# A change to a kernel

A Trainium2 kernel in raw Bass. Each change is traced through the code before it is run; then its result is given, and at the end why.

## The inputs

From the reference program:

~~~python
kernel_name = 'mk_adaln_attn_ffn_d2_seqx_r8_2a09cc'
~~~

The reference program's inputs, by name, type and shape:

~~~text
x: float32 [32, 32, 256]
itok_B_1_198: int32 [32]
itok_B_0_7: int32 [32]
cond_1: float32 [32, 1]
itok_Bx257_0_4111: int32 [32, 257]
itok_B_37_3939: int32 [32]
L0_cond_weights: float32 [200, 32, 32]
L0_attn_ln_g: float32 [256]
L0_attn_ln_b: float32 [256]
L0_attn_Wq: float32 [256, 256]
L0_attn_bq: float32 [256]
L0_attn_Wk: float32 [256, 256]
L0_attn_bk: float32 [256]
L0_attn_Wv: float32 [256, 256]
L0_attn_bv: float32 [256]
L0_attn_Wo: float32 [256, 256]
L0_attn_bo: float32 [256]
L0_cond2_Wg: float32 [256, 1024]
L0_cond2_Wu: float32 [256, 1024]
L0_cond2_Wd: float32 [1024, 256]
L0_cond2_Ag: float32 [8, 256, 16]
L0_cond2_Bg: float32 [8, 16, 1024]
L0_cond2_Au: float32 [8, 256, 16]
L0_cond2_Bu: float32 [8, 16, 1024]
L0_cond2_Ad: float32 [8, 1024, 16]
L0_cond2_Bd: float32 [8, 16, 256]
L0_ffn_w_gate: float32 [1024, 256]
L0_ffn_w_up: float32 [1024, 256]
L0_ffn_w_down: float32 [256, 1024]
L1_cond_Wq: float32 [256, 256]
L1_cond_Wk: float32 [256, 256]
L1_cond_Wv: float32 [256, 256]
L1_cond_Wo: float32 [256, 256]
L1_attn_Wq: float32 [256, 256]
L1_attn_Wk: float32 [256, 256]
L1_attn_Wv: float32 [256, 256]
L1_attn_Wo: float32 [256, 256]
L1_attn_bank_weights: float32 [16, 4]
L1_attn_memories: float32 [4, 16, 16, 16]
L1_attn_memory_norms: float32 [4, 16, 16]
L1_cond2_Wq: float32 [256, 256]
L1_cond2_Wk: float32 [128, 256]
L1_cond2_Wv: float32 [128, 256]
L1_cond2_Wo: float32 [256, 256]
L1_cond2_q_norm_scale: float32 [32]
L1_cond2_k_norm_scale: float32 [32]
L1_cond2_k_blocks: float32 [4112, 4, 16, 32]
L1_cond2_v_blocks: float32 [4112, 4, 16, 32]
L1_ffn_Wr: float32 [16, 256]
L1_ffn_bias: float32 [16]
L1_ffn_Wg: float32 [16, 256, 128]
L1_ffn_Wu: float32 [16, 256, 128]
L1_ffn_Wd: float32 [16, 128, 256]
L1_ffn_sWg: float32 [256, 128]
L1_ffn_sWu: float32 [256, 128]
L1_ffn_sWd: float32 [128, 256]
~~~

## The kernel

This version passes the check below. Parts that the changes do not touch are left out, as marked.

~~~python
import itertools
from contextlib import ExitStack
import numpy as np
import concourse.bass as bass
from concourse import mybir
F32 = mybir.dt.float32
F32R = mybir.dt.float32r
I32 = mybir.dt.int32
U32 = mybir.dt.uint32
ALU = mybir.AluOpType
ACT = mybir.ActivationFunctionType
AXX = mybir.AxisListType.X
# ... lines 13 to 16 left out
NT = T // P
# ... lines 18 to 82 left out
def layout(i):
# ... lines 84 to 87 left out
    f["mix_table"] = i["L0_cond_weights"].reshape(-1, 32)
# ... lines 89 to 161 left out
def program(nc, small_at, x_tok_d, x_feat_d, mix_table, small_d, ints_d, wA_d, wB_d, wF_d, wG_d, wL_d, wP_d,
# ... lines 163 to 167 left out
    with ExitStack() as ctx:
        sems = {}
        def sem(name):
            if name not in sems:
                sems[name] = ctx.enter_context(nc.semaphore(name))
            return sems[name]
# ... lines 174 to 208 left out
        mix_w = cut(work, 12288, 256).rearrange("p (g f) -> p g f", g=NT)
# ... lines 210 to 220 left out
        mix_rows = int_buf(NT)
# ... lines 222 to 262 left out
        class Attention:
# ... lines 264 to 273 left out
            def wait(self, engine, name, count):
                engine.wait_ge(self.s(name), count + (0 if self.biased else ATT_TOTAL[name]))
# ... lines 276 to 561 left out
        class Gated:
# ... lines 563 to 589 left out
            def count(self, name, n):
                for layer in self.earlier:
                    n += (4 if name in ("out", "x_hi", "x_lo") else
                          layer.n_splits if name in ("gu_hi", "gu_lo", "dn_hi", "dn_lo") else
                          0 if name in ("z_done", "z_ready", "z_hi", "z_lo", "zd_ready", "sum_done") else layer.n_units)
                return n
            def wait(self, engine, name, n):
                engine.wait_ge(self.s(name), self.count(name, n))
# ... lines 598 to 1525 left out
        def after(n, t=work, top=[r0 + 704]):
# ... lines 1527 to 1530 left out
        before = after(P)
# ... lines 1532 to 1537 left out
        rows_of = [rows_both[:, c] for c in range(2)]
# ... lines 1539 to 1723 left out
                done(tt(place[:, g], place[:, g], over, ALU.add))
                yield
            else:
                done(tt(second_delta, ahead[1], known, ALU.subtract))
                settled()
                done(tt(later, later, over_experts(second_delta), ALU.mult))
                settled()
                done(tt(place[:, g], place[:, g], later, ALU.add))
            settled()
            done(tt(own, place[:, g].unsqueeze(1).to_broadcast([P, 2, 4, NE]), pick[:, :, g], ALU.mult))
            yield
            settled()
            done(reduce(placef[:, :, g], own, AXX, ALU.add))
            yield
            settled()
            nc.vector.tensor_copy(placei[:, :, g], placef[:, :, g]).then_inc(sem("route_place"), 1)
            state["route_step"] = step[0]
        def route_vector(dve):
            for c in range(2):
                nc.vector.tensor_copy(rows_of[c][:, :, D + 1].bitcast(I32), token_id[:, c * NT:(c + 1) * NT])\
                    .then_inc(sem("route_step1"), 1)
            for c in range(2):
                nc.vector.tensor_tensor(rows_of[c][:, 0:4, D], rst[:, 0:4, c], rst[:, 0:4, 4], ALU.mult)\
                    .then_inc(sem("route_step1"), 1)
            for _ in state["first_half"]:
                pass
            for _ in route_half(dve, 1):
                pass
        def over_vector(dve):
            tt, ts = nc.vector.tensor_tensor, nc.vector.tensor_scalar
            step = [state["route_step"]]
            def link(ins):
                ins.then_inc(sem("route_step1"), 1)
                step[0] += 1
                dve.wait_ge(sem("route_step1"), step[0])
            by_tile = lambda a: a.unsqueeze(1).to_broadcast([P, NOVER, NE])
            number = ebase[:, 0:NOVER].unsqueeze(2).to_broadcast([P, NOVER, NE])
            link(tt(tiles[1], tiles[1], tiles[0], ALU.subtract))
            link(nc.vector.scalar_tensor_tensor(ahead[1], ahead[1], upto[0][:, NE - 1:NE], ahead[0], ALU.add, ALU.subtract))
            link(nc.vector.scalar_tensor_tensor(upto[1], tiles[1], float(P), ahead[1], ALU.mult, ALU.add))
            yield
            link(tt(over_oh, by_tile(ahead[0]), number, ALU.is_le))
            yield
            for edge, sign in ((upto[0], ALU.subtract), (ahead[1], ALU.add), (upto[1], ALU.subtract)):
                link(tt(over_b, by_tile(edge), number, ALU.is_le))
                link(tt(over_oh, over_oh, over_b, sign))
                yield
            link(tt(over_t, over_oh, by_tile(const("e16")), ALU.mult))
            yield
            link(nc.vector.tensor_reduce(jw, over_t, AXX, ALU.add))
            link(ts(jw, jw, float(P), const("slot_at"), ALU.mult, ALU.add))
            nc.vector.tensor_copy(over_w, jw).then_inc(sem("route_place"), 1)
        PIECES = (slice(0, 1), slice(1, 6), slice(6, NE), slice(NE, N_TILE))
        def tile_x(t):
            return x_tile[:, t, :]
        def tile_w(t):
            return w_low[:, t, :] if t < LOW else w_high[:, t - LOW, :] if t < NE else w_over[t - NE]
        def experts_tensor(pe):
            def turn(t):
                pe.wait_ge(sem(f"x_read{sum(t >= piece.start for piece in PIECES) - 1}"), 16)
                if t >= 2:
                    pe.wait_ge(sem("tile_x"), t - 1)
                for k in range(KC):
                    tr = nc.tensor.transpose(ps[:, 6 + t % 2, k * P:(k + 1) * P], tile_x(t)[:, k * P:(k + 1) * P], ident)
                tr.then_inc(sem("tile_turned"), 1)
            def gate_up(t):
                pe.wait_ge(sem("tile_x"), t + 1)
                if t >= NE:
                    pe.wait_ge(sem(f"w_over{(t - NE) % 3}"), 16 * ((t - NE) // 3 + 1))
                if t >= 2:
                    pe.wait_ge(sem("tile_h"), t - 1)
                for m in range(2):
                    for k in range(KC):
                        mm = nc.tensor.matmul(ps[:, t % 2, m * P:(m + 1) * P], tile_w(t)[:, (2 * m + k) * P:(2 * m + k + 1) * P],
                                              x_turned[:, t % 2, k * P:(k + 1) * P], start=(k == 0), stop=(k == KC - 1))
                mm.then_inc(sem("tile_gu"), 1)
            def down(t):
                pe.wait_ge(sem("tile_h"), t + 1)
                if t >= 2:
                    pe.wait_ge(sem("tile_y"), t - 1)
# ... lines 1804 to 1814 stand in the diff
                    down(t - 2)
            for q in range(4):
                pe.wait_ge(sem("chosen_sum"), q + 1)
                for k in range(KC):
                    for g in (2 * q, 2 * q + 1):
                        tr = nc.tensor.transpose(ps[:, 2 * q + k, (g % 2) * P:(g % 2 + 1) * P], chosen[:, g, 0, k * P:(k + 1) * P],
                                                 ident)
                tr.then_inc(sem("chosen_turned"), 1)
        def experts_vector(dve):
            def keep_x(t):
                dve.wait_ge(sem("tile_turned"), t + 1)
                if t >= 2:
                    dve.wait_ge(sem("tile_gu"), t - 1)
                nc.vector.tensor_copy(x_turned[:, t % 2, :], ps[:, 6 + t % 2, 0:D]).then_inc(sem("tile_x"), 1)
            def hidden(t):
                dve.wait_ge(sem("tile_act"), t + 1)
                if t >= 2:
                    dve.wait_ge(sem("tile_down"), t - 1)
                nc.vector.tensor_tensor(unit_h[:, t % 2, :], ps[:, t % 2, P:2 * P], unit[:, t % 2, :], ALU.mult)\
                    .then_inc(sem("tile_h"), 1)
            for t in range(N_TILE + 1):
                if t < N_TILE:
                    keep_x(t)
                if t >= 1:
                    hidden(t - 1)
            for q in range(5):
                if q < 4:
                    g = slice(2 * q, 2 * q + 2)
                    dve.wait_ge(sem(f"chosen{q}"), 16)
                    nc.vector.tensor_tensor(chosen[:, g, 0], chosen[:, g, 0], chosen[:, g, 1], ALU.add).then_inc(sem("chosen_sum"), 1)
                if q >= 1:
                    h = q - 1
                    dve.wait_ge(sem("chosen_turned"), h + 1)
                    to = xT[:, :, h * D:(h + 1) * D]
                    nc.vector.tensor_tensor(to, ps[:, 2 * h:2 * h + 2, 0:D], to, ALU.add).then_inc(sem("ffn_out"), 1)
        def experts_scalar(act):
            for t in range(N_TILE + 1):
                if t < N_TILE:
                    act.wait_ge(sem("tile_gu"), t + 1)
                    if t >= 2:
                        act.wait_ge(sem("tile_h"), t - 1)
                    nc.scalar.activation(unit[:, t % 2, :], ps[:, t % 2, 0:P], ACT.Silu).then_inc(sem("tile_act"), 1)
                if t >= 1:
                    u = t - 1
                    act.wait_ge(sem("tile_down"), u + 1)
                    if u == 0:
                        act.wait_ge(sem("sent"), 16 * 2 * NT)
                    if u >= 8 and u % 4 == 0:
                        act.wait_ge(sem(f"y_sent{u // 4 % 2}"), 64 * (u // 8))
                    nc.scalar.activation(y_tile[:, u % 8, :], ps[:, 4 + u % 2, 0:D], ACT.Copy, scale=tile_x(u)[:, D:D + 1])\
                        .then_inc(sem("tile_y"), 1)
        def send_half(pool, h):
            if h == 0:
                pool.wait_ge(sem("sorted_blank"), 16)
                pool.wait_ge(sem("route_step1"), 4)
            pool.wait_ge(sem("route_place"), h + 1)
            for b in (2 * h, 2 * h + 1):
                for c in range(2):
                    pool.wait_ge(sem("rows_kept"), 2 * b + c + 1)
                    for g in (2 * b, 2 * b + 1):
                        nc.gpsimd.indirect_dma_start(
                            sorted_d, bass.IndirectOffsetOnAxis(ap=placei[:, c, g:g + 1].bitcast(U32), axis=0),
                            rows_of[c][:, g, :], None).then_inc(sem("sent"), 16)
        def experts_gpsimd(pool):
            send = nc.gpsimd.indirect_dma_start
            by = lambda rows: bass.IndirectOffsetOnAxis(ap=rows.bitcast(U32), axis=0)
            for t in range(N_TILE):
                pool.wait_ge(sem("tile_y"), t + 1)
                send(chosen_d, by(tile_x(t)[:, D + 1:ROW]), y_tile[:, t % 8, :], None, bounds_check=2 * T - 1, oob_is_err=False)\
                    .then_inc(sem(f"y_sent{t // 4 % 2}"), 16)
        def route_exponents(act, h):
            g = slice(4 * h, 4 * h + 4)
            act.wait_ge(sem(f"route_step{h}"), ROUTE_SHIFTED[h])
            nc.scalar.activation(prb[:, g], prb[:, g], ACT.Exp).then_inc(sem("route_exp"), 1)
            nc.scalar.activation(rst[:, g, 0:2], rst[:, g, 0:2], ACT.Exp).then_inc(sem("route_exp"), 1)
        def keep_rows(act, b):
            act.wait_ge(sem("rows_made"), b + 1)
            for c in range(2):
                nc.scalar.activation(rows_of[c][:, 2 * b:2 * b + 2, 0:D],
                                     ps[:, ROW_BANK[b], :].rearrange("p (g f) -> p g f", g=2), ACT.Copy)\
                    .then_inc(sem("rows_kept"), 1)
        def route_scalar(act):
            keep_rows(act, 1)
            route_exponents(act, 1)
            keep_rows(act, 2)
            keep_rows(act, 3)
        att_a = Attention(xnT, 0, ("mix_out", 0), ("ld_wA", 16), True, xT)
        att_b = Attention(xT, 2048, ("ffn_out", 4), ("ld_late", 48), False, None)
        att_b.first_wait = fold_query
        att_b.beside_tensor = lambda pe, c: lin_query(pe, 0, c)
        att_b.beside_vector = lin_first_vector
        att_b.beside_scalar = lin_first_scalar
        def weights(base, *shapes):
            got = []
            for k, n in shapes:
                got.append(cut(wbig, base, k * n).rearrange("p (k n) -> p k n", k=k))
                base += k * n
            return got
        ag, au, wguA, wdA, bd = weights(0, (KC, P), (KC, P), (2 * KC + 2, HID), (HID // P, D + P), (1, D))
        wguB, wdB = weights(wF_d.shape[1], (2 * KC, HID), (HID // P, D))
        shared = w_high[:, NE - LOW, :]
        wguE, wdE = [shared[:, a:a + n * w].rearrange("p (k n) -> p k n", k=n) for a, n, w in ((0, 2 * KC, P), (2 * D, 1, D))]
        lora = {"first": [ag, au], "down_second": bd[:, 0, :]}
        state = {}
        def prep_vector(first):
            def run(dve, i):
                if "prep" not in state:
                    state["prep"] = prep_run(dve)
                state["prep"](PREP[first + i])
            return run
        def prep_tensor(pe, i):
            if i != SPREAD_UNIT:
                return
            pe.wait_ge(sem("prep_step"), N_SPREAD)
            nc.tensor.transpose(ps[:, 3, 0:B], krow[:, 0:P], ident[0:B, 0:B])
            nc.tensor.matmul(ps[:, 3, B:NGT], last32.rearrange("p q j -> p (q j)"), row("seqdiv"), start=True, stop=True)
            nc.tensor.matmul(ps[:, 3, 64:64 + 3 * B * NWR], row("ones"), spread.rearrange("p k b s -> p (k b s)"),
                             start=True, stop=True).then_inc(sem("prep_spread"), 1)
        def angles_scalar(act, i):
            if i != 15:
                return
            act.wait_ge(sem("prep_step"), N_PREP)
            nc.scalar.activation(sinb.rearrange("p g f -> p (g f)"), ang[:, :], ACT.Sin).then_inc(sem("rope_ready"), 1)
            nc.scalar.activation(cosb.rearrange("p g f -> p (g f)"), angc[:, :], ACT.Sin).then_inc(sem("rope_ready"), 1)
            lin_coef_scalar(act)
        def gather(dst, table, rows, bound=None):
            return nc.gpsimd.indirect_dma_start(
                dst, None, table, bass.IndirectOffsetOnAxis(ap=rows.bitcast(U32), axis=0),
                **({} if bound is None else {"bounds_check": bound, "oob_is_err": False}))
        def cached_rows(pool, i):
            if i == 0:
                pool.wait_ge(sem("ffn_z_done"), 4)
                pool.wait_ge(sem("prep_step"), N_SPREAD + 3)
            for t in range(i * B // UNITS, (i + 1) * B // UNITS):
                gather(kv[:, t, :], cache, key_rowi[:, t:t + 1]).then_inc(sem("cached"), 16)
        ffn_a = Gated([], xT, wguA, wdA, HID // P, ("att_out", 0), "ld_wF", ("att_pv_done", NT), ("att_pv_done", NT),
                      lora=lora, out_to=yT, extra_tensor=prep_tensor, extra_vector=prep_vector(0))
        ffn_b = Gated([ffn_a], yT, wguB, wdB, HID // P, ("ffn_out", 0), "ld_wG", ("ffn_up_done", 15), ("ffn_down_done", 15),
                      add=True, out_to=xT, extra_vector=prep_vector(UNITS), extra_scalar=angles_scalar, extra_gpsimd=cached_rows)
        ffn_a.following, ffn_b.early = ffn_b, 1
        moe = Gated([ffn_a, ffn_b], None, None, wdE, 1, None, "ld_wE", None, None)
        SHARED_BANK, SUM_BANK = ((7, LOGIT_BANK), (3, 2)), ((0, 1), (4, 5))
        def shared_tensor(pe):
            gu = shared_gu.rearrange("p (k m j) -> p k m j", k=KC, m=2)
            def gate_up(n):
                for m in range(2):
                    if SHARED_BANK[n][m] == LOGIT_BANK:
                        pe.wait_ge(sem("route_step1"), ROUTE_BIASED[1])
                    if SHARED_BANK[n][m] == 2:
                        pe.wait_ge(sem("route_place"), 2)
                    for k in range(KC):
                        mm = nc.tensor.matmul(ps[:, SHARED_BANK[n][m], :], gu[:, k, m, :], oT[:, k, n * HALF:(n + 1) * HALF],
                                              start=(k == 0), stop=(k == KC - 1))
                    mm.then_inc(sem("ffn_gate_done" if m == 0 else "ffn_up_done"), 1)
            def down(n):
                moe.wait(pe, "h_ready", n + 1)
                for oc in range(KC):
# ... lines 1972 to 1981 stand in the diff
            next(over)
            next(over)
            for n in range(2):
                moe.wait(dve, "up_done", n + 1)
                moe.wait(dve, "act_ready", n + 1)
                nc.vector.tensor_tensor(hid[:, n, :], ps[:, SHARED_BANK[n][1], :], gated[:, n, :], ALU.mult)\
                    .then_inc(sem("ffn_h_ready"), 1)
                next(over)
                next(over)
            for n in range(2):
                moe.wait(dve, "down_done", n + 1)
                for oc in range(KC):
                    to = xT[:, oc, n * HALF:(n + 1) * HALF]
                    nc.vector.tensor_tensor(to, ps[:, SUM_BANK[n][oc], :], to, ALU.add).then_inc(sem("ffn_out"), 1)
            for _ in over:
                pass
        def shared_scalar(act):
            for n in range(2):
                moe.wait(act, "gate_done", n + 1)
                nc.scalar.activation(gated[:, n, :], ps[:, SHARED_BANK[n][0], :], ACT.Silu).then_inc(sem("ffn_act_ready"), 1)
        block = ctx.enter_context(nc.Block())
        @block.sync
        def _(sp):
            sp.dma_start(ints[:, :], ints_d).then_inc(sem("ld_ints"), 16)
            sp.dma_start(x_tok.rearrange("p g f -> p (g f)"), x_tok_d).then_inc(sem("ld_x_tok"), 16)
            sp.dma_start(small[:, 0:n_early], small_d[:, 0:n_early]).then_inc(sem("ld_early"), 16)
            for pair in range(NT // 2):
                sp.wait_ge(sem(f"mix_gather{pair}"), 32)
                if pair == 1:
                    sp.dma_start(wmid[:, 0:2048], wA_d).then_inc(sem("ld_wA"), 16)
            sp.dma_start(small[:, n_early:], small_d[:, n_early:]).then_inc(sem("ld_small"), 16)
            sp.dma_start(xT.rearrange("p c t -> p (c t)"), x_feat_d).then_inc(sem("ld_x_feat"), 16)
            n = wF_d.shape[1]
            pieces = 3
            cuts = [n * i // pieces for i in range(pieces + 1)]
            for i in range(pieces):
                sp.wait_ge(sem("att_scores_done"), i + 1)
                sp.dma_start(wbig[:, cuts[i]:cuts[i + 1]], wF_d[:, cuts[i]:cuts[i + 1]]).then_inc(sem("ld_wF"), 16)
            sp.wait_ge(sem("att_scores_done"), 4)
            sp.dma_start(wbig[:, n:n + wG_d.shape[1]], wG_d).then_inc(sem("ld_wG"), 16)
            sp.dma_start(wmid[:, 2048:4096], wB_d).then_inc(sem("ld_late"), 16)
            sp.dma_start(wmid[:, 4096:4096 + wL_d.shape[1]], wL_d).then_inc(sem("ld_late"), 16)
            sp.dma_start(wrt[:, :], wR_d).then_inc(sem("ld_late"), 16)
            sp.wait_ge(sem("att_out"), ATT_TOTAL["out"])
            sp.dma_start(sorted_d.rearrange("(t p) f -> p t f", p=P),
                         blank.unsqueeze(1).to_broadcast([P, N_TILE, ROW])).then_inc(sem("sorted_blank"), 16)
            sp.wait_ge(sem("ffn_out"), 8)
            sp.dma_start(wpage, wP_d).then_inc(sem("ld_wP"), 16)
            sp.dma_start(shared_gu, wE_d[NE * P:(NE + 1) * P, 0:2 * D]).then_inc(sem("ld_wP"), 16)
            for n in range(2):
                sp.wait_ge(sem("page_rot"), n + 1)
                sp.wait_ge(sem("page_v_raw"), n + 1)
                sp.dma_start(new_kv[n * HALF:(n + 1) * HALF, :].rearrange("(g p) f -> p g f", p=P),
                             newkv[:, 4 * n:4 * n + 4, :]).then_inc(sem("page_new"), 16)
            sp.wait_ge(sem("lin_scaled"), 16)
            sp.wait_ge(sem("lin_mem"), 4)
            sp.wait_ge(sem("overlay1"), 16 * 10)
            by_expert = wE_d.rearrange("(e p) f -> p e f", p=P)
            sp.dma_start(w_high, by_expert[:, LOW:NE + 1, :]).then_inc(sem("ld_wE"), 16)
            sp.dma_start(w_low, by_expert[:, 0:LOW, :]).then_inc(sem("ld_wE_low"), 16)
            sp.wait_ge(sem("sent"), 16 * 2 * NT)
            sp.wait_ge(sem("page_pv"), B // 4)
            for n, t in enumerate(PIECES):
                sp.dma_start(x_tile[:, t, :], sorted_d.rearrange("(t p) f -> p t f", p=P)[:, t, :]).then_inc(sem(f"x_read{n}"), 16)
            sp.wait_ge(sem("route_place"), 3)
            sp.wait_ge(sem("ffn_out"), moe.count("out", 4))
            for j in range(NOVER):
                if j >= 3:
                    sp.wait_ge(sem(f"w_over{j % 3}"), 16 * (j // 3))
                row = nc.sync.value_load(over_w[0:1, j:j + 1], min_val=0, max_val=NE * P)
                sp.dma_start(w_over[j], wE_d[bass.ds(row, P), :]).then_inc(sem(f"w_over{j % 3}"), 16)
            sp.wait_ge(sem("y_sent0"), 16 * 16)
            sp.wait_ge(sem("y_sent1"), 16 * 15)
            for q in range(4):
                sp.dma_start(chosen[:, 2 * q:2 * q + 2].rearrange("p g c f -> p g (c f)"),
                             chosen_d.rearrange("(g p c) f -> p g (c f)", c=2, p=P)[:, 2 * q:2 * q + 2])\
                    .then_inc(sem(f"chosen{q}"), 16)
            for q in range(4):
                sp.wait_ge(sem("ffn_out"), moe.count("out", 4 + q + 1))
                sp.dma_start(out.rearrange("(c p) t -> p c t", p=P)[:, :, q * D:(q + 1) * D],
                             xT[:, :, q * D:(q + 1) * D]).then_inc(sem("stored"), 16)
            sp.wait_ge(sem("stored"), 64)
        @block.gpsimd
        def _(pool):
            pool.wait_ge(sem("mix_rows"), 1)
            for g in range(NT):
                gather(mix_w[:, g, :], mix_table, mix_rows[:, g:g + 1]).then_inc(sem(f"mix_gather{g // 2}"), 16)
            att_a.gpsimd(pool)
            ffn_a.gpsimd(pool)
            ffn_b.gpsimd(pool)
            pool.wait_ge(sem("ffn_down_done"), ffn_b.count("down_done", 16))
            nc.gpsimd.memset(vpar.rearrange("p g a h d -> p (g a h d)"), 0.0).then_inc(sem("zeroed"), 1)
            nc.gpsimd.memset(pdiag.rearrange("p r h q -> p (r h q)"), 0.0).then_inc(sem("zeroed"), 1)
            pool.wait_ge(sem("cached"), 16 * B)
            att_b.gpsimd(pool)
            pool.wait_ge(sem("att_pv_done"), 2 * NT)
            nc.gpsimd.tensor_tensor(token_low, const("token").unsqueeze(1).to_broadcast([P, 3, P]),
                                    const("quad")[:, 0:3].unsqueeze(2).to_broadcast([P, 3, P]), ALU.mult)\
                .then_inc(sem("page_token"), 1)
            nc.gpsimd.tensor_tensor(token_high, const("token"), const("quad")[:, 3:4].to_broadcast([P, P]), ALU.mult)\
                .then_inc(sem("page_token"), 1)
            pool.wait_ge(sem("prep_step"), N_PREP)
            order = [t for q4 in range(B // 4) for t in [B + q4] + list(range(4 * q4, 4 * q4 + 4))]
            pool.wait_ge(sem("page_new"), 32)
            pool.wait_ge(sem("page_rot"), 2)
            for n, t in enumerate(order):
                q4 = n // 5
                if q4 >= 4 and n % 5 == 0:
                    pool.wait_ge(sem(f"overlay{q4 % 4}"), 16 * 5)
                gather(kv[:, t, :], new_kv, new_rowi[:, t:t + 1], T - 1).then_inc(sem(f"overlay{q4 % 4}"), 16)
            send_half(pool, 0)
            send_half(pool, 1)
            experts_gpsimd(pool)
        @block.scalar
        def _(act):
            act.wait_ge(sem("masks"), 1)
            z = zeros.unsqueeze(1).to_broadcast([P, 8, 512])
            nc.scalar.activation(vpar.rearrange("p g a h d -> p g (a h d)"), z, ACT.Copy).then_inc(sem("zeroed"), 1)
            nc.scalar.activation(pdiag.rearrange("p r h q -> p (r h q)").rearrange("p (k x) -> p k x", k=8), z, ACT.Copy)\
                .then_inc(sem("zeroed"), 1)
            for h in range(2):
                act.wait_ge(sem("mix_var"), h + 1)
                nc.scalar.activation(rstd[:, 4 * h:4 * h + 4], rstd[:, 4 * h:4 * h + 4], ACT.Sqrt)\
                    .then_inc(sem("mix_sqrt"), 1)
            att_a.scalar(act)
            ffn_a.scalar(act)
            ffn_b.scalar(act)
            act.wait_ge(sem("ffn_down_done"), ffn_b.count("down_done", 16))
            att_b.scalar(act)
            lin_scalar(act)
            page_scalar(act)
            route_scalar(act)
            shared_scalar(act)
            experts_scalar(act)
        @block.vector
        def _(dve):
            nc.vector.memset(zeros, 0.0).then_inc(sem("masks"), 1)
            dve.wait_ge(sem("ld_ints"), 16)
            nc.vector.scalar_tensor_tensor(mix_rows, ints[:, 0:NT], 32.0, ints[:, ints_d.shape[1] - NT:ints_d.shape[1]],
                                           ALU.mult, ALU.add).then_inc(sem("mix_rows"), 1)
            dve.wait_ge(sem("ld_early"), 16)
            nc.vector.tensor_scalar(admask[:, :], ints[:, 2 * NT:2 * NT + B], const("adapter"), None, ALU.is_equal)\
                .then_inc(sem("masks"), 1)
            nc.vector.memset(blank[:, 0:D + 1], 0.0).then_inc(sem("masks"), 1)
            nc.vector.tensor_copy(blank[:, D + 1:ROW].bitcast(I32), no_token).then_inc(sem("masks"), 1)
            nc.vector.tensor_scalar(temps[:, :], const("temp"), 4.0, 0.25, ALU.min, ALU.mult).then_inc(sem("masks"), 1)
            def mix_moments(pair):
                dve.wait_ge(sem("mixed"), 2 * pair + 2)
                for g in (2 * pair, 2 * pair + 1):
                    nc.vector.bn_stats(stats[:, g, :], ps[:, pair, (g % 2) * D:(g % 2 + 1) * D]).then_inc(sem("mix_moments"), 1)
                for g in (2 * pair, 2 * pair + 1):
                    dve.wait_ge(sem("mix_moments"), 4 * pair + g % 2 + 1)
                    nc.vector.bn_aggr(meanvar[:, g, :], stats[:, g, :]).then_inc(sem("mix_moments"), 1)
            def mix_normalize(h):
                q = slice(4 * h, 4 * h + 4)
                dve.wait_ge(sem("mix_moments"), 8 * h + 8)
                nc.vector.tensor_scalar(rstd[:, q], meanvar[:, q, 1], 1e-5, None, ALU.add).then_inc(sem("mix_var"), 1)
                dve.wait_ge(sem("mix_sqrt"), h + 1)
                nc.vector.reciprocal(rstd[:, q], rstd[:, q]).then_inc(sem("mix_rstd"), 1)
                dve.wait_ge(sem("mix_rstd"), h + 1)
                for g in range(4 * h, 4 * h + 4):
                    nc.vector.tensor_scalar(xn_tok[:, g, :], ps[:, g // 2, (g % 2) * D:(g % 2 + 1) * D],
                                            meanvar[:, g, 0:1], rstd[:, g:g + 1], ALU.subtract, ALU.mult)\
                        .then_inc(sem("mix_norm"), 1)
            def mix_affine(h):
                for c in range(KC):
                    dve.wait_ge(sem("mix_turned"), 2 * h + c + 1)
                    nc.vector.tensor_scalar(xnT[:, c, h * HALF:(h + 1) * HALF], ps[:, 4 + 2 * c + h, :],
                                            const("ln_g")[:, c:c + 1], const("ln_b")[:, c:c + 1], ALU.mult, ALU.add)\
                        .then_inc(sem("mix_out"), 1)
            mix_moments(0)
            mix_moments(1)
            mix_normalize(0)
            mix_moments(2)
            mix_affine(0)
            mix_moments(3)
            mix_normalize(1)
            mix_affine(1)
            att_a.vector(dve)
            dve.wait_ge(sem("masks"), 5)
            ffn_a.vector(dve)
            ffn_b.vector(dve)
            lin_coef(dve)
            keep_fold(dve)
            att_b.vector(dve)
            lin_vector(dve)
            page_vector(dve)
            route_vector(dve)
            shared_vector(dve)
            experts_vector(dve)
        @block.tensor
        def _(pe):
            pe.wait_ge(sem("ld_x_tok"), 16)
            def mix(g):
                pe.wait_ge(sem(f"mix_gather{g // 2}"), 32)
                for j in range(4):
                    q = slice(32 * j, 32 * j + 32)
                    mm = nc.tensor.matmul(ps[q, g // 2, (g % 2) * D:(g % 2 + 1) * D], mix_w[q, g, :], x_tok[q, g, :],
                                          start=True, stop=True)
                mm.then_inc(sem("mixed"), 1)
            def mix_turn(h):
                for c in range(KC):
                    for g in range(4 * h, 4 * h + 4):
                        pe.wait_ge(sem("mix_norm"), g + 1)
                        tr = nc.tensor.transpose(ps[:, 4 + 2 * c + h, (g % 4) * P:(g % 4 + 1) * P],
                                                 xn_tok[:, g, c * P:(c + 1) * P], ident)
                    tr.then_inc(sem("mix_turned"), 1)
            for g in range(6):
                mix(g)
            pe.wait_ge(sem("ld_early"), 16)
            mix_turn(0)
            mix(6)
            mix(7)
            att_a.second_input = lambda: mix_turn(1)
            att_a.tensor(pe)
            ffn_a.tensor(pe)
            ffn_b.tensor(pe)
            att_b.tensor(pe)
            lin_tensor(pe)
            page_tensor(pe)
            route_tensor(pe)
            shared_tensor(pe)
            experts_tensor(pe)
def kernel(**inputs):
    import concourse.bacc as _bacc
    from concourse.bass_utils import run_bass_kernel_spmd as _run
    nc = _bacc.Bacc("TRN2", target_bir_lowering=False, num_devices=1)
    arrays, args = {}, []
    packed, small_at = layout({k: np.asarray(v) for k, v in inputs.items()})
    for name in ("x_tok", "x_feat", "mix_table", "small", "ints", "wA", "wB", "wF", "wG", "wL", "wP", "cache", "wR", "wE"):
        a = np.ascontiguousarray(packed[name])
        arrays[f"in_{name}_dram"] = a
        args.append(nc.dram_tensor(f"in_{name}_dram", a.shape, mybir.dt.from_np(a.dtype), kind="ExternalInput").ap())
    args.append(nc.dram_tensor("out_0_dram", (D, T), F32, kind="ExternalOutput").ap())
    program(nc, small_at, *args)
    r = _run(nc, [arrays], core_ids=[0])
    return r.results[0]["out_0_dram"].T.reshape(B, S, D)
~~~

## The check

Each version is built for the chip and then run in the instruction-level simulator with its race detector on. The run must end, and the outputs must be finite and agree with the reference within bounds. A version can fail by a data race, a semaphore race, a deadlock, NaN or inf, wrong values, a read of memory that it has not written, or a refusal by the build. The simulator fills memory that was never written with NaN and refuses most reads of bytes that still belong to an earlier tile.

## Change 1, to the kernel above

~~~diff
--- before.py
+++ after.py
@@ -1804,11 +1804,12 @@
                 nc.tensor.matmul(ps[:, 4 + t % 2, 0:D], unit_h[:, t % 2, :], tile_w(t)[:, 2 * D:3 * D], start=True, stop=True)\
                     .then_inc(sem("tile_down"), 1)
             pe.wait_ge(sem("ffn_h_ready"), moe.count("h_ready", 2))
-            pe.wait_ge(sem("ffn_out"), moe.count("out", 4))
-            pe.wait_ge(sem("ld_wE_low"), 16)
             for t in range(N_TILE + 2):
                 if t < N_TILE:
                     turn(t)
+                if t == 1:
+                    pe.wait_ge(sem("ffn_out"), moe.count("out", 4))
+                    pe.wait_ge(sem("ld_wE_low"), 16)
                 if 1 <= t <= N_TILE:
                     gate_up(t - 1)
                 if t >= 2:
@@ -1972,10 +1973,13 @@
                     mm = nc.tensor.matmul(ps[:, SUM_BANK[n][oc], :], wdE[:, 0, oc * P:(oc + 1) * P], hid[:, n, :], start=True, stop=True)
                 mm.then_inc(sem("ffn_down_done"), 1)
             gate_up(0)
+            pe.wait_ge(sem("sent"), 16 * 8)
             gate_up(1)
             pe.wait_ge(sem("rows_kept"), 8)
             pe.wait_ge(sem("ld_wE"), 16)
+            pe.wait_ge(sem("sent"), 16 * 12)
             down(0)
+            pe.wait_ge(sem("sent"), 16 * 15)
             down(1)
         def shared_vector(dve):
             over = over_vector(dve)
~~~

### Trace

1. Hunk by hunk.
   - Hunk 1 (`experts_tensor`): the waits `ffn_out >= moe.count("out", 4)` and `ld_wE_low >= 16` move from before the loop to trip t == 1, after `turn(1)`. `turn(0)` and `turn(1)` write PSUM banks 6 and 7.
   - Hunk 2 (`shared_tensor`): PE gains `sent >= 128` between `gate_up(0)` and `gate_up(1)`, `sent >= 192` before `down(0)`, and `sent >= 240` before `down(1)`. No buffer or shape changes.

2. Hunk 1, banks. `turn(t)` writes `ps[:, 6 + t % 2, ...]`, so bank 6 at t=0 and bank 7 at t=1. The skipped `ffn_out` wait guards DVE reads of `SUM_BANK` = (0,1),(4,5), which neither transpose touches. Does bank 7 still have a reader? It is `SHARED_BANK[0][0]`, read by the Silu that increments `ffn_act_ready`. DVE waits on that before `ffn_h_ready`, and PE still waits for `h_ready` 2 before the loop. Row banks are covered by `rows_kept >= 8`, waited on before `down(0)`. The value of LOGIT_BANK is left out, but its shared read also precedes `h_ready`. Banks 6 and 7 close.

3. Hunk 1, operands. `turn` reads `tile_x(t)` after `x_read0` (tile 0) or `x_read1` (tiles 1..5) reaches 16. The first `w_low` read is in `gate_up(0)`, at t=1, after the moved `ld_wE_low` wait. `gate_up(0)` writes bank 0 after `ffn_out`. At t=2 `turn(2)` waits for `tile_x >= 1`, as before.

4. Could `keep_x(0)` now overwrite something early through `x_turned`? Its place is left out. DVE runs `shared_vector` to its end first, including `down_done` for both n, and only then `experts_vector`. The copy also waits for `tile_turned`, which PE increments behind both `down` calls. No new overlap is opened against the shared matmuls.

5. Hunk 2, progress. Does `sent` need anything PE has not yet issued? `send_half(0)` needs `sorted_blank`, `route_step1 >= 4`, `route_place >= 1` and `rows_kept` up to 4. `send_half(1)` needs `route_place >= 2` and `rows_kept` up to 8. Scalar runs `route_scalar` before `shared_scalar`, DVE runs `route_vector` before `shared_vector`, and PE runs `route_tensor` first. The SP weight load feeding `ld_wE` sits before SP's own `sent` wait. Within the printed lines no cycle appears; all 16 scatters can be issued without `gate_up(1)` or `down`.

6. Hunk 2, meaning of the counts. `send_half` runs b in (2h, 2h+1), c in 0..1, g in two values: 8 scatters per half, 16 in total, each `.then_inc(sem("sent"), 16)`, final value 256. Before the change the printed waits on `sent` are all `16 * 2 * NT` = 256 (NT = 8), the full total, which only one set of increments can meet.

7. Can `sent >= 128` be met by anything but scatters 0..7? Pool does not wait on `sent` between halves. Once `route_place` is 2 and rows are kept, scatter 8 may be issued while scatter 7 is in flight. The Trainium skill's DMA page says the 16 SDMA engines finish independently and that two in-flight DMAs sharing a semaphore can fill each other's count. So 128 can be made of early +1s from scatter 8 with some of scatter 7 missing.

8. `sent >= 192`: scatters 8..15 follow each other with only `rows_kept` waits between, none on completion. Scatter 12's increments can stand in for scatter 11's. `sent >= 240`: scatters 14 and 15 differ only in g and have no wait between them, so part of 15 plus part of 14 meets 240. No PE wait orders these increments.

9. Does a consumer need those bytes? `gate_up(1)` and `down` read `shared_gu`, `oT`, `wdE` and `hid`, not `sorted_d`; the waits only pace PE. The sorted rows are still read after 256, so values stay right. The ambiguity is in the semaphore wait itself. Elsewhere some in-flight DMAs get split semaphores: `overlay{q4 % 4}` with a refill wait, `w_over{j % 3}`, `y_sent{t // 4 % 2}`, `chosen{q}`. Each printed wait there names a complete set.

10. Weighing: hunk 1 holds, and no data race, hang or value change follows from either hunk. The remaining fault is that partial thresholds on `sent` can be met by different increments, plainest at 240. The forecast is a semaphore race reported on the new PE waits; the doubt is whether the detector objects when no data depends on them.

Verdict before the run: it fails with a semaphore race (chance of passing: 17 in 100).

### Result

The version failed with a semaphore race.

~~~text
SemaphoreRace: PE (I-6638) waits for semaphore $126 sent >= 128, which can be met by Pool (I-848) (incremented it to 16), Pool (I-851) (incremented it to 32), Pool (I-855) (incremented it to 48), Pool (I-858) (incremented it to 64), Pool (I-862) (incremented it to 80), Pool (I-865) (incremented it to 96), Pool (I-869) (incremented it to 112), Pool (I-872) (incremented it to 128) and also by Pool (I-855) (incremented it to 48), Pool (I-858) (incremented it to 64), Pool (I-862) (incremented it to 80), Pool (I-865) (incremented it to 96), Pool (I-869) (incremented it to 112), Pool (I-872) (incremented it to 128), Pool (I-877) (incremented it to 144), Pool (I-880) (incremented it to 160): on hardware the wait may pass after either.
~~~

## Trying a fix

Step 7 found it: `sent >= 128` is met by I-848 to I-872, or without I-848 and I-851 but with I-877 and I-880. Step 8's 192 and 240 share it. Waiting on Pool before scatters 8, 12 and 15 completes each set and keeps the 256 total.

~~~diff
--- before.py
+++ after.py
@@ -1874,4 +1874,7 @@
                     pool.wait_ge(sem("rows_kept"), 2 * b + c + 1)
                     for g in (2 * b, 2 * b + 1):
+                        n_sent = 2 * b + 2 * c + g
+                        if n_sent in (8, 12, 15):
+                            pool.wait_ge(sem("sent"), 16 * n_sent)
                         nc.gpsimd.indirect_dma_start(
                             sorted_d, bass.IndirectOffsetOnAxis(ap=placei[:, c, g:g + 1].bitcast(U32), axis=0),
~~~

`2 * b + 2 * c + g` numbers the scatters 0 to 15 in issue order, so Pool waits for 128, 192 and 240 when exactly those increments have been issued. Every later increment then follows the counted ones, which settles the three PE waits. Pool waits only for its own earlier transfers, so no cycle appears. The remaining doubt is a fault of hunk 1 that the first message hid, for instance through the left-out place of `x_turned`. Chance of passing: 85 in 100.

The patched version passed the check.

The run confirms that with Pool's three waits the thresholds 128, 192 and 240 each stand for one complete set; the patched version was not run on a chip. The patch cures the fault and keeps both hunks. It gives up the overlap on Pool between scatters 7 and 8, 11 and 12, and 14 and 15. Hunk 1 passed along with it, and no run tested that hunk alone.

## Why change 1 failed

For a wait for at least a count, an increment that the wait did not count is safe when it is ordered after the wait or after the increments that the wait counted. Scatters 8 and 9 (I-877 and I-880) were ordered after neither: Pool issued them without waiting on `sent` or on PE's new wait. This agrees with the Trainium skill's DMA page: DMAs in flight on one semaphore can fill each other's count. Before the change, the printed waits on `sent` asked for all 256, which only the full set meets.

On a chip the wait could pass early, but the printed PE reads behind it (`shared_gu`, `oT`, `wdE`, `hid`) take nothing from the scatters. SP reads `sorted_d` only after 256. Only the checker objects.

The trace in hindsight. The forecast was right, and step 7 decided it. The set in the message misses scatters 0 and 1, where step 7 imagined scatter 7 unfinished; the mechanism is the same. The counts in steps 6 to 8 hold: 8 scatters per half, 256 in total, thresholds 128, 192 and 240. Steps 2, 4 and 5 touched left-out lines (the value of `LOGIT_BANK`, the place of `x_turned`, the body of `route_tensor`). The result settles the doubt in step 10: the checker objects although no data depends on the wait. The thresholds 192 and 240 of step 8 were not run separately; the patched version keeps them and orders the scatters beyond each one behind it. It also keeps the moved waits of hunk 1, and it passed with them.

To carry over. When a change adds a wait on part of a semaphore's total, check that every increment beyond that threshold is ordered after the wait or after the increments that the wait means to count, even when the wait only paces an engine and guards no data.
